# A change to a kernel

A Trainium2 kernel in raw Bass. Each change is traced through the code before it is run; then its result is given, and at the end why.

## The inputs

From the reference program:

~~~python
kernel_name = 'mk_adaln_d1_jaxref_r8_3c0ce7'
~~~

The reference program's inputs, by name, type and shape:

~~~text
L0_attn_hidden_states: float32 [1, 2048, 256]
L0_attn_in_proj_w: float32 [1024, 256]
L0_attn_conv_w: float32 [512, 1, 4]
L0_attn_conv_b: float32 [512]
L0_attn_x_proj_w: float32 [160, 512]
L0_attn_dt_proj_w: float32 [512, 128]
L0_attn_dt_proj_b: float32 [512]
L0_attn_A_log: float32 [512, 16]
L0_attn_D: float32 [512]
L0_attn_out_proj_w: float32 [256, 512]
L0_ffn_gate_w: float32 [64, 256]
L0_ffn_gu_w: float32 [64, 128, 256]
L0_ffn_dp_w: float32 [64, 256, 64]
L0_ffn_sh_gate_w: float32 [64, 256]
L0_ffn_sh_up_w: float32 [64, 256]
L0_ffn_sh_down_w: float32 [256, 64]
L0_ffn_sh_gate1_w: float32 [1, 256]
L0_c: float32 [1, 256]
L0_wmod: float32 [256, 1536]
~~~

## The kernel

This version passes the check below. Parts that the changes do not touch are left out, as marked.

~~~python
from contextlib import ExitStack
import concourse.bass as bass
from concourse import mybir
P = 128
def adaln_mamba_moe(nc, x_in, in_proj, conv_w, conv_b, x_proj, dt_proj, dt_b, a_log, d_skip,
                    out_proj, router, pair_w, cond, wmod, out):
    fp32 = mybir.dt.float32
    bf16 = mybir.dt.bfloat16
    i32 = mybir.dt.int32
    ALU = mybir.AluOpType
    ACT = mybir.ActivationFunctionType
    AX = mybir.AxisListType
    L, H = x_in.shape
    KH = H // P
    DB = conv_b.shape[1]
    TAPS = conv_w.shape[2]
    N = a_log.shape[2]
    R = dt_proj.shape[0]
    E = router.shape[2] - 1
    PAIRS = pair_w.shape[0]
    T = 512
    CH = L // T
    TT = T // P
# ... lines 24 to 38 left out
    ROUND = PIECES + DB
    FREE = 1
    ctx = ExitStack()
    with ctx:
        def sb(name, shape, dt=fp32):
            return ctx.enter_context(nc.sbuf_tensor(name, shape, dt))
        def sem(name):
            return ctx.enter_context(nc.semaphore(name))
# ... lines 47 to 49 left out
        w_xp = sb("w_xp", [P, DB, R + 2 * N])
        w_dt = sb("w_dt", [R, DB * P])
        b_dt = sb("b_dt", [P, DB])
        a_neg = sb("a_neg", [P, DB, N])
        d_sk = sb("d_sk", [P, DB])
        w_out = sb("w_out", [P, DB, H])
        w_rt = sb("w_rt", [P, KH, E + 1])
# ... lines 57 to 60 left out
        c_rep = sb("c_rep", [P, KH, P])
        ones = sb("ones", [P, P])
        mod_col = sb("mod_col", [P, 6 * KH])
        ga_row = sb("ga_row", [P, 1, H])
        gb_col = sb("gb_col", [P, KH])
        gb_tmp = sb("gb_tmp", [P, KH])
        x_tok = [sb(f"x_tok{i}", [P, TT, H]) for i in range(3)]
        x_norm = sb("x_norm", [P, TT, H])
        x_norm_in = sb("x_norm_in", [P, TT, H])
        x_mid = [sb(f"x_mid{i}", [P, TT, H]) for i in range(2)]
# ... lines 71 to 87 left out
        ga_tmp = z_gate[:, 0:1, 0:H]
# ... lines 89 to 95 left out
        w_down = sb("w_down", [P, SLOTS, H])
# ... lines 97 to 113 left out
        bank = [ctx.enter_context(nc.psum_tensor(f"bank{i}", [P, T], fp32)) for i in range(8)]
        gate_ps, up_ps, out_ps = bank[0:2], bank[2], bank[4:6]
        b_ps = bank[3]
        b_ps_first = bank[5]
# ... lines 118 to 128 left out
        def da_bank(p, i, c, e):
            if in_seam(p, i, c, e):
                return bank[5] if p == 1 else bank[3]
            if p == 0:
                return bank[6 + e]
            return bank[1] if i == 0 and e == 0 else bank[6]
# ... lines 135 to 138 left out
        def piece_bank(index):
            if index < PIECES:
                b = (index - KH) % DB if index < KH + DB else index - KH - DB - 1
                return bank[(6, 7, 2, 3)[b]] if KH <= index < KH + DB or KH + DB < index < PIECES - 1 \
                    else bank[5 if index in (1, PIECES - 1) else 4]
            if index < ROUND + PIECES:
                return bank[4]
            return bank[4] if index % ROUND >= PIECES and index % 2 else bank[7]
        def reads(done):
            c, rest = divmod(done, ROUND)
            return c * (PIECES - DB) + min(rest, KH) + max(min(rest, PIECES) - KH - DB, 0)
        def pieces_in_flight(index):
            return 1 if index > ROUND + PIECES and index % ROUND > PIECES else 0
        logits_ps, w_ps = bank[3], bank[5]
        after_logits = logits_ps[:, 0:TT * (E + 1)].rearrange("p (t e) -> p t e", e=E + 1)
        e_val, sh_th = after_logits[:, :, 0:E], after_logits[:, :, E:E + 1]
# ... lines 155 to 160 stand in the diff
        dve_setup = sem("dve_setup")
        dve_setup_steps = sem("dve_setup_steps")
        silu_c_th = sem("silu_c_th")
        silu_c_rep = sem("silu_c_rep")
        mod_ready = sem("mod_ready")
        setup_done = sem("setup_done")
        w_out_gated = sem("w_out_gated")
        zeros_ready = sem("zeros_ready")
        a_ready = sem("a_ready")
        x_arrived = sem("x_arrived")
        x_free = sem("x_free")
        dve_pre = sem("dve_pre")
        dve_post = sem("dve_post")
        xn_ready = sem("xn_ready")
        xn2_ready = sem("xn2_ready")
        xn2T_ready = sem("xn2T_ready")
        piece_ready = sem("piece_ready")
# ... lines 178 to 218 left out
        stored = sem("stored")
        gated = sem("gated")
        attn_ready = sem("attn_ready")
        logits_ready = sem("logits_ready")
        negmax_ready = sem("negmax_ready")
        e_val_ready = sem("e_val_ready")
        wtok_ready = sem("wtok_ready")
        wT_ready = sem("wT_ready")
        w_fm_ready = sem("w_fm_ready")
        w_written = sem("w_written")
        block = ctx.enter_context(nc.Block())
        def wait_alone(eng, signal, value):
            eng.wait_ge(signal, value)
            eng.sem_inc(waits_passed, 1)
        SA, CA, GA, SB, CB, GB = range(6)
        def col(j, k):
# ... lines 235 to 241 stand in the diff
            return slice(0, SH) if is_shared(j) else slice(0, P)
        def at_quarters(eng, p, quarter, piece):
            for k in range(QUARTERS):
                quarter(k // SLOTS, k % SLOTS)
                piece(k)
        @block.sync
        def _(sp):
            sp.sem_inc(stored, FREE)
            sp.dma_start(c_col[:], cond).then_inc(cond_in, 16)
            sp.dma_start(x_tok[0][:], x_in[0:T, :].rearrange("(t p) h -> p t h", p=P)).then_inc(x_arrived, 16)
            for k in range(KH):
# ... lines 253 to 267 stand in the diff
                    .then_inc(x_arrived, 16)
            def write_bc(c):
                sp.wait_ge(piece_read, KH + 2 if c == 0 else reads(c * ROUND + PIECES))
                sp.dma_start(bc_dram[c % 2], bc_low[:]).then_inc(bc_written, 16)
            def load_b(p, i, hf):
                before, body = (p - 1, BODIES - 1) if isinstance(i, int) and i == 0 else (p, i - 1)
                if before > 0 and b_in_psum(before, body):
                    wait_alone(sp, b_ps_ready, b_copies(before, body, hf))
                else:
                    wait_alone(sp, dbu_done[hf], (i + p * BODIES) * 2 + FREE)
                sp.dma_start(b_rep[:, hf, :], bc_dram[p % 2][bass.ds(i * HALVES + hf, 1), :].to_broadcast([P, T])) \
                    .then_inc(b_arrived[hf], 16)
            def load_c(p, i, hf):
                wait_alone(sp, prod_done[hf], (i + p * BODIES) * SLOTS + FREE)
                sp.dma_start(c_repl[:, hf, :],
                             bc_dram[p % 2][bass.ds(i * HALVES + hf + N, 1), :].to_broadcast([P, T])) \
                    .then_inc(c_arrived[hf], 16)
            def load_gate_up(m, j, s):
                if not isinstance(j, int) or j >= SLOTS:
                    sp.wait_ge(up_ready, j - SLOTS + m * PAIRS + 1)
                elif m > 0:
                    sp.wait_ge(up_ready, m * PAIRS - (SLOTS - j) % SLOTS)
                else:
                    sp.wait_ge(conv_ready, 2 * DB)
                sp.dma_start(w_gu[:, s, :], pair_w[bass.ds(j, 1), :, 0:GU].rearrange("a p n -> (a p) n")) \
                    .then_inc(gu_arrived[s], 16)
            def load_down(m, j, s, before):
                wait_alone(sp, pair_done[s], m * LOADS[s] + before + FREE)
                sp.dma_start(w_down[:, s, :], pair_w[bass.ds(j, 1), :, GU:].rearrange("a p n -> (a p) n")) \
                    .then_inc(down_arrived[s], 16)
            def load_routing(m, j, s):
                for e in range(2):
                    sp.dma_start(w_rep[64 * e:64 * e + 64, s, :],
                                 w_dram[m % 2][bass.ds(j * 2 + e, 1), :].to_broadcast([64, T])) \
                        .then_inc(wrep_arrived[s], 16)
            def store(m):
                sp.wait_ge(out_ready, (m + 1) * (TT // 2))
# ... lines 305 to 310 stand in the diff
                scan, moe = p < CH, p > 0
                if p == 0:
                    sp.wait_ge(bc_written, 16)
                if p + 2 < CH:
                    load_x(p + 2)
                def quarter(i, c):
                    loaded = p > 0 and i == 0
                    if scan and c == 0 and not loaded:
                        load_b(p, i, 1)
                    elif scan and c == 2 and not (isinstance(i, int) and i == BODIES - 1):
                        load_b(p, i + 1, 0)
                    if moe and isinstance(i, int) and i == 1 and c == 0:
                        sp.wait_ge(w_written, 16 * (m + 1))
                        for j in range(SLOTS):
                            load_routing(m, j, j)
                    if scan and c % 2 == 0 and not loaded:
                        load_c(p, i, c // 2)
# ... lines 328 to 333 left out
                def piece(k):
                    if k == 26 and p + 1 < CH:
                        write_bc(p + 1)
                    if moe:
# ... lines 338 to 342 left out
                        elif k == 2 and m >= 1:
                            store(m - 1)
                        elif SLOTS < k < 2 * SLOTS:
# ... lines 346 to 349 left out
                at_quarters(sp, p, quarter, piece)
                if p + 1 < CH:
                    sp.wait_ge(bc_written, 16 * (p + 2))
# ... lines 353 to 362 left out
            sp.wait_ge(stored, 16 * CH + FREE)
            sp.wait_ge(w_written, 16 * CH)
            sp.wait_ge(bc_written, 16 * CH)
        @block.gpsimd
        def _(pool):
# ... lines 368 to 373 left out
            def make_dtu(p):
                if p > 0:
                    for signal in dbu_done:
                        pool.wait_ge(signal, p * QUARTERS // HALVES + FREE)
                for half in range(1 if p == 0 else 0, 2):
                    blocks = slice(2 * half, 2 * half + 2)
                    pool.wait_ge(dt_ready, p * DB + 2 * half + 2)
                    nc.gpsimd.tensor_tensor(dtu[:, blocks, :], dt[p % 2][:, blocks, :], u[:, blocks, :],
                                            ALU.mult).then_inc(dtu_ready, 1)
# ... lines 383 to 389 left out
                    d = 2 * r + e
                    pool.wait_ge(scan_done, g * 2 * SLOTS + 2 * c + e + 1 + 2 * FREE)
                    nc.gpsimd.tensor_tensor(prod[:, r, e, :], states[:, hf, d, :], c_repl[:, hf, :],
                                            ALU.mult).then_inc(prod_done[hf], 1)
                    if d == DB - 1:
                        nc.gpsimd.tensor_copy(carry[:, :, bass.ds(i * HALVES + hf, 1)],
                                              states[:, hf, :, T - 1:T]).then_inc(carry_saved[hf], 1)
                    if p > 0:
                        pool.wait_ge(y_started, p)
                        pool.wait_ge(prod_done[hf], g * SLOTS + d + 1 + FREE)
                        nc.gpsimd.tensor_tensor(y[:, d, :], y[:, d, :], prod[:, r, e, :],
                                                ALU.add).then_inc(acc_done, 1)
            def shared_inputs(i):
                pool.wait_ge(b_arrived[1], (i + 1) * 16)
                pool.wait_ge(scan_done, i * 2 * SLOTS + 2 * FREE)
                nc.gpsimd.tensor_tensor(d_bu_shared[:], dtu[:, 2:4, :],
                                        b_rep[:, 1:2, :].to_broadcast([P, 2, T]), ALU.mult) \
# ... lines 407 to 421 stand in the diff
                    if c == 1:
                        shared_inputs(i)
                    quarter(0, i, c)
            for i in range(SHARED, BODIES):
                for c in range(SLOTS):
                    quarter(0, i, c)
            for p in range(1, CH):
                make_dtu(p)
                for i in range(BODIES):
                    for c in range(SLOTS):
                        quarter(p, i, c)
        @block.scalar
        def _(sca):
            sca.wait_ge(cond_in, 16 * (KH + 1))
            nc.scalar.activation(c_th[:], c_col[:], ACT.Tanh, scale=0.5).then_inc(silu_c_th, 1)
            sca.wait_ge(dve_setup, 1)
            def modulate(dst, ps, cj, sj, k, done):
                nc.scalar.activation(dst[:, k, :], ps[:], ACT.Identity, bias=col(sj, k), scale=col(cj, k)) \
                    .then_inc(done, 1)
            def gate_piece(p, k):
                if 1 <= k < 1 + DB:
# ... lines 443 to 447 left out
                    sca.wait_ge(piece_ready, index + 1)
                    nc.scalar.activation(tmp_c[:, b, :], piece_bank(index)[:], ACT.Tanh, scale=0.5) \
                        .then_inc(z_ready, 1)
            def pre_piece(c, k):
                first = c * ROUND
# ... lines 453 to 456 left out
                for b in range(DB):
                    _, tap_slot, _, tanh_slot, _ = conv_slots(c, b)
                    ps = piece_bank(first + KH + b)
# ... lines 460 to 462 left out
                for b in range(DB):
                    _, tap_slot, _, tanh_slot, _ = conv_slots(c, b)
                    ps = piece_bank(first + KH + b)
                    if k == tap_slot:
                        sca.wait_ge(piece_ready, first + KH + b + 1)
# ... lines 468 to 472 left out
                if 6 <= k < 6 + KH:
                    index = first + k - 6
                    sca.wait_ge(piece_ready, index + 1)
                    modulate(h_attn, piece_bank(index), CA, SA, k - 6, piece_read)
                elif k == 18:
                    index = first + KH + DB
                    sca.wait_ge(piece_ready, index + 1)
                    nc.scalar.activation(dt_low[:], piece_bank(index)[:], ACT.Copy).then_inc(piece_read, 1)
                elif 20 <= k < 20 + DB:
                    b = k - 20
                    index = first + KH + DB + 1 + b
                    sca.wait_ge(piece_ready, index + 1)
                    nc.scalar.activation(dt[c % 2][:, b, :], piece_bank(index)[:], ACT.Identity,
                                         bias=b_dt[:, b:b + 1]).then_inc(piece_read, 1)
                elif k == 25:
                    index = first + PIECES - 1
                    if c > 0:
                        sca.wait_ge(bc_written, 16 * c)
                    sca.wait_ge(piece_ready, index + 1)
# ... lines 492 to 499 left out
            def start_y(p):
                sca.wait_ge(gated, p * DB)
                sca.wait_ge(u_ready, (p + 1) * DB)
                for b in range(DB):
                    last = nc.scalar.activation(y[:, b, :], u[:, b, :], ACT.Copy, scale=d_sk[:, b:b + 1])
                last.then_inc(y_started, 1)
            def decay(p, i, c, e):
# ... lines 507 to 509 left out
                nc.scalar.activation(da_bank(p, i, c, e)[:], dt[p % 2][:, d, :], ACT.Exp,
                                     scale=a_neg[:, d, bass.ds(i * HALVES + c // 2, 1)]).then_inc(da_ready, 1)
# ... lines 512 to 518 left out
            def pair_tanh(m, j, q):
# ... lines 520 to 522 left out
                nc.scalar.activation(act[rows, q, :], gate_ps[q][rows, :], ACT.Tanh, scale=0.5).then_inc(th_ready, 1)
# ... lines 524 to 528 left out
            def router(p, k):
# ... lines 530 to 536 left out
                elif k == 2:
# ... lines 538 to 543 left out
            def first_chunk():
                def take_conv(b):
                    ps = piece_bank(KH + b)
                    sca.wait_ge(piece_ready, KH + b + 1)
# ... lines 548 to 556 left out
                for kh in range(KH):
                    sca.wait_ge(piece_ready, kh + 1)
                    modulate(h_attn, piece_bank(kh), CA, SA, kh, piece_read)
                take_conv(0)
                take_conv(1)
                sca.wait_ge(weights_in, NLOAD)
                nc.scalar.activation(a_neg[:], a_neg[:], ACT.Exp).then_inc(a_ready, 1)
# ... lines 564 to 569 left out
                sca.wait_ge(piece_ready, KH + DB + 1)
                nc.scalar.activation(dt_low[:], piece_bank(KH + DB)[:], ACT.Copy).then_inc(piece_read, 1)
                sca.wait_ge(piece_ready, KH + DB + 2)
                nc.scalar.activation(bc_low[:], piece_bank(PIECES - 1)[0:2 * N, :], ACT.Copy).then_inc(piece_read, 1)
                for b in range(DB):
                    sca.wait_ge(piece_ready, KH + DB + 2 + b + 1)
                    nc.scalar.activation(dt[0][:, b, :], piece_bank(KH + DB + 1 + b)[:], ACT.Softplus,
                                         bias=b_dt[:, b:b + 1]).then_inc(dt_ready, 1)
# ... lines 578 to 581 left out
            for p in range(CH + 1):
# ... lines 583 to 590 left out
                def quarter(i, c):
                    if scan and moe and i == 0:
                        if c == 0:
                            decay(p, 0, 2, 1)
                        elif c == 1:
                            decay(p, 0, 3, 0)
                            decay(p, 0, 3, 1)
                        elif c == 3:
# ... lines 599 to 606 left out
                def piece(k):
# ... lines 608 to 611 left out
                    if moe:
                        router(m, k)
# ... lines 614 to 635 left out
                if scan:
                    for k in range(KH):
                        sca.wait_ge(xn2T_ready, p * KH + k + 1)
                        modulate(h_moe, bank[6 + k], CB, SB, k, moe_ready)
# ... lines 640 to 648 left out
        def _(dve):
            v = nc.vector
            def steps(counted, base):
                count = [base]
                def step(ins):
                    ins.then_inc(counted, 1)
                    count[0] += 1
                def sync():
                    dve.wait_ge(counted, count[0])
                return step, sync
            step, sync = steps(dve_setup_steps, 0)
            pre_step, pre_sync = steps(dve_pre, 0)
            post_step, post_sync = steps(dve_post, 0)
            def norm_stats(step, sync, src, first):
                for t in range(TT):
                    step(v.bn_stats(stats[:, first + t, :], src[:, t, :]))
                sync()
                for t in range(TT):
                    step(v.bn_aggr(mean_var[:, first + t, :], stats[:, first + t, :]))
                sync()
            def norm_root(step, sync, first, end):
                cols = slice(first, end)
                step(v.tensor_scalar(var_eps[:, cols], mean_var[:, cols, 1], EPS, None, ALU.add))
                sync()
                step(v.tensor_scalar(newton[:, cols].bitcast(i32), var_eps[:, cols].bitcast(i32), 1, None,
                                     ALU.arith_shift_right))
                sync()
                step(v.tensor_scalar(rstd[:, cols].bitcast(i32), newton[:, cols].bitcast(i32), -1.0, float(0x5F3759DF),
                                     ALU.mult, ALU.add))
                sync()
                for _ in range(3):
                    step(v.tensor_tensor(newton[:, cols], rstd[:, cols], rstd[:, cols], ALU.mult))
                    sync()
                    step(v.scalar_tensor_tensor(newton[:, cols], newton[:, cols], -0.5, var_eps[:, cols],
                                                ALU.mult, ALU.mult))
                    sync()
                    step(v.scalar_tensor_tensor(rstd[:, cols], newton[:, cols], 1.5, rstd[:, cols],
                                                ALU.add, ALU.mult))
                    sync()
            def norm_apply(dst, src, first, ready):
                for t in range(TT):
                    last = v.tensor_scalar(dst[:, t, :], src[:, t, :], mean_var[:, first + t, 0:1],
                                           rstd[:, first + t:first + t + 1], ALU.subtract, ALU.mult)
                last.then_inc(ready, 1)
            def setup():
# ... lines 694 to 698 left out
                step(v.memset(carry[:], 0.0))
                step(v.memset(u_raw[:, :, T:T + TAPS - 1], 0.0))
                step(v.memset(w_tok[:], 0.0))
                step(v.memset(ones[:], 1.0))
                dve.wait_ge(silu_c_th, 1)
                step(v.scalar_tensor_tensor(c_col[:], c_th[:], 1.0, c_col[:], ALU.add, ALU.mult))
                sync()
                step(v.tensor_scalar(c_col[:], c_col[:], 0.5, None, ALU.mult))
                sync()
                for k in range(KH):
                    last = v.tensor_scalar(c_rep[:, k, :], ones[:], c_col[:, k:k + 1], None, ALU.mult)
                last.then_inc(silu_c_rep, 1)
            def setup_attention():
                dve.wait_ge(mod_ready, 1)
                v.tensor_copy(mod_col[:, SA * KH:SA * KH + KH], gate_ps[0][:, SA * KH:SA * KH + KH])
                step(v.tensor_scalar(mod_col[:, CA * KH:CA * KH + KH], gate_ps[0][:, CA * KH:CA * KH + KH],
                                     1.0, None, ALU.add))
                sync()
                dve.wait_ge(conv_in, 16 * 3)
                step(v.tensor_scalar(w_conv[:], w_conv[:], 0.5, None, ALU.mult))
                step(v.tensor_scalar(b_conv[:], b_conv[:], 0.5, None, ALU.mult))
                sync()
                dve.sem_inc(dve_setup, 1)
            def setup_rest():
                dve.wait_ge(a_ready, 1)
                dve.wait_ge(ident_ready, 2)
                for b in range(DB):
# ... lines 726 to 732 stand in the diff
                                     1.0, None, ALU.add))
                g_col = mod_col[:, GB * KH:GB * KH + KH]
                for g, tmp, dst in ((ga_row[:], ga_tmp, ga_row[:]), (g_col, gb_tmp[:], gb_col[:])):
                    step(v.tensor_scalar(tmp, g, 0.0, 2.0, ALU.is_ge, ALU.mult))
                    sync()
                    step(v.scalar_tensor_tensor(dst, g, -1.0, g, ALU.mult, ALU.max))
                    sync()
                    step(v.tensor_scalar(dst, dst, 0.25, None, ALU.max))
                    sync()
                    step(v.scalar_tensor_tensor(dst, tmp, -1.0, dst, ALU.add, ALU.mult))
                sync()
                dve.sem_inc(setup_done, 1)
            def gate_piece(p, k):
                if 1 <= k < 1 + DB:
                    b = k - 1
                    dve.wait_ge(z_ready, p * DB + b + 1)
# ... lines 749 to 751 left out
            def pre_piece(c, k):
# ... lines 753 to 759 left out
                for b in range(DB):
                    _, _, conv_slot, _, u_slot = conv_slots(c, b)
                    ps = piece_bank(c * ROUND + KH + b)
                    if k == conv_slot and c != 1:
                        dve.wait_ge(tap_ready, c * DB + b + 1)
                        for tap in range(TAPS - 1):
                            ins = v.scalar_tensor_tensor(ps[:], u_raw[:, b, tap:tap + T], w_conv[:, b, tap:tap + 1],
                                                         ps[:], ALU.mult, ALU.add)
                            if tap < TAPS - 2:
                                pre_step(ins)
                                pre_sync()
                            else:
                                ins.then_inc(conv_ready, 1)
            def inputs(p, i, c):
# ... lines 774 to 785 left out
                elif r == 0:
# ... lines 787 to 806 left out
            def pair_gate(m, j, q):
                dve.wait_ge(th_ready, j + m * PAIRS + 1)
                rows = rows_of(j)
                v.scalar_tensor_tensor(act[rows, q, :], act[rows, q, :], 1.0, gate_ps[q][rows, :], ALU.add, ALU.mult) \
                    .then_inc(act_ready, 1)
            def pair_up(m, j, q):
# ... lines 813 to 815 left out
                up = gate_ps[q][SH:2 * SH, :] if is_shared(j) else up_ps[:]
                v.tensor_tensor(gate_ps[q][rows, :], act[rows, q, :], up, ALU.mult).then_inc(product_ready, 1)
            def pair_weigh(m, j, s, arrivals):
# ... lines 819 to 824 left out
                v.tensor_tensor(inter[rows, q, :], gate_ps[q][rows, :], w_rep[rows, s, :], ALU.mult).then_inc(inter_ready, 1)
            def finish(m):
                x = x_mid[m % 2]
                for k in range(TT // 2):
                    dve.wait_ge(oT_ready, m * (TT // 2) + k + 1)
                    v.tensor_tensor(x[:, 2 * k:2 * k + 2, :], x[:, 2 * k:2 * k + 2, :],
                                    out_t_ps[k][:].rearrange("p (t h) -> p t h", h=H), ALU.add) \
                        .then_inc(out_ready, 1)
            def gating(p):
# ... lines 834 to 838 left out
                for b in range(DB):
                    v.scalar_tensor_tensor(tmp_c[:, b, :], bank[b][:] if p == 0 else y[:, b, :], 0.5,
                                           z_gate[:, b, :], ALU.mult, ALU.mult).then_inc(gated, 1)
            def next_stats(c):
                dve.wait_ge(xn_ready, c)
                dve.wait_ge(x_arrived, (c + 1) * 16)
                norm_stats(post_step, post_sync, x_tok[c % 3], TT)
            def residual(p):
# ... lines 847 to 849 left out
                for k in range(TT // 2):
                    tiles = slice(2 * k, 2 * k + 2)
                    dve.wait_ge(attn_ready, p * (TT // 2) + k + 1)
                    v.tensor_tensor(x[:, tiles, :], bank[6 + k][:].rearrange("p (t h) -> p t h", h=H),
                                    x_tok[p % 3][:, tiles, :], ALU.add).then_inc(x_free, 1)
# ... lines 855 to 861 left out
                norm_root(post_step, post_sync, 0, 2 * TT if p + 2 < CH else TT)
                norm_apply(x_norm, x, 0, xn2_ready)
            def router(p, k):
# ... lines 865 to 877 left out
                elif k == 1:
# ... lines 879 to 895 left out
            def first_chunk():
                def conv(b):
                    dve.wait_ge(tap_ready, b + 1)
                    ps = piece_bank(KH + b)
                    for tap in range(TAPS - 1):
                        ins = v.scalar_tensor_tensor(ps[:], u_raw[:, b, tap:tap + T], w_conv[:, b, tap:tap + 1],
                                                     ps[:], ALU.mult, ALU.add)
                        if tap < TAPS - 2:
                            pre_step(ins)
                            pre_sync()
                        else:
                            ins.then_inc(conv_ready, 1)
                def silu(b):
                    dve.wait_ge(u_th_ready, b + 1)
                    v.scalar_tensor_tensor(u[:, b, :], tmp_b[:, b, :], 1.0, piece_bank(KH + b)[:], ALU.add, ALU.mult) \
                        .then_inc(u_ready, 1)
                dve.wait_ge(dve_setup_steps, 4)
                v.tensor_copy(u_raw[:, :, 0:TAPS - 1], u_raw[:, :, T:T + TAPS - 1]).then_inc(hist_saved, 1)
                dve.wait_ge(x_arrived, 16)
                norm_stats(pre_step, pre_sync, x_tok[0], TT)
# ... lines 916 to 921 stand in the diff
                    silu(b - 2)
# ... lines 923 to 937 stand in the diff
                scan, moe = p < CH, p > 0
                m = p - 1
                def quarter(i, c):
                    pair = moe and not (isinstance(i, int) and i == 0)
                    j = (i - 1) * SLOTS + c
                    if not moe:
                        inputs(p, i, c)
                        if i > 0 or c > 0:
                            beside(i * SLOTS + c - 1)
                        unit(p, i, c, 0)
                        unit(p, i, c, 1)
                    elif not scan:
                        if pair:
                            pair_gate(m, j, c % 2)
                            pair_up(m, j, c % 2)
                            pair_weigh(m, j, c, i)
                    elif i == 0:
# ... lines 955 to 957 left out
                        elif c < SLOTS - 1:
# ... lines 959 to 964 left out
                    else:
# ... lines 966 to 973 left out
                        elif not (isinstance(i, int) and i == BODIES - 1):
# ... lines 975 to 980 left out
                def beside(k):
                    if moe:
                        router(m, k)
# ... lines 984 to 1011 left out
                for j in late[3:4]:
                    late_pair(m, j)
                if p + 1 < CH:
                    unit(p + 1, 0, 1, 0)
                for j in late[4:]:
                    late_pair(m, j)
                if p + 2 < CH:
                    dve.wait_ge(piece_ready, (p + 1) * ROUND + KH)
                    norm_apply(x_norm_in, x_tok[(p + 2) % 3], TT, xn_ready)
            finish(CH - 1)
        @block.tensor
        def _(pe):
            mm = nc.tensor.matmul
            def setup():
                for signal in pair_done + summed:
                    pe.sem_inc(signal, FREE)
                pe.wait_ge(zeros_ready, 1)
# ... lines 1029 to 1048 stand in the diff
                last.then_inc(mod_ready, 1)
            def piece_free(index):
                done = index - pieces_in_flight(index)
                if done <= 0:
                    return
                c, last = divmod(done - 1, ROUND)
                if KH <= last < KH + DB:
                    pe.wait_ge(u_ready, c * DB + last - KH + 1)
                elif last >= PIECES:
                    pe.wait_ge(z_read, c * DB + last - PIECES + 1)
                else:
                    pe.wait_ge(piece_read, reads(done))
            def in_proj_piece(index, b):
                piece_free(index)
                for kh in range(KH):
                    last = mm(piece_bank(index)[:], w_in[:, kh, b * P:(b + 1) * P], h_attn[:, kh, :],
                              start=(kh == 0), stop=(kh == KH - 1))
                last.then_inc(piece_ready, 1)
# ... lines 1067 to 1069 left out
            def pre_piece(c, k):
                first = c * ROUND
                if 5 <= k < 5 + KH:
                    kh = k - 5
                    index = first + kh
                    piece_free(index)
                    pe.wait_ge(xn_ready, c + 1)
                    for t in range(TT):
                        last = nc.tensor.transpose(piece_bank(index)[:, t * P:(t + 1) * P],
                                                   x_norm_in[:, t, kh * P:(kh + 1) * P], ident[:])
                    last.then_inc(piece_ready, 1)
                for b in range(DB):
                    if k == conv_slots(c, b)[0]:
                        if b == 0:
                            pe.wait_ge(piece_read, reads(first + KH))
                            pe.wait_ge(conv_in, 16 * 3)
                        in_proj_piece(first + KH + b, b)
                    if c == 1 and k == conv_slots(c, b)[2]:
                        pe.wait_ge(tap_ready, c * DB + b + 1)
                        pe.wait_ge(diag_ready, DB * (TAPS - 1))
                        for tap in range(TAPS - 1):
                            last = mm(piece_bank(first + KH + b)[:], conv_diag(b, tap), u_raw[:, b, tap:tap + T],
                                      start=False, stop=(tap == TAPS - 2), skip_group_check=True)
                        last.then_inc(conv_ready, 1)
                if k in (17, 23):
                    index = first + (KH + DB if k == 17 else PIECES - 1)
                    piece_free(index)
                    rows = slice(0, R) if k == 17 else slice(R, R + 2 * N)
                    dst = piece_bank(index)[:] if k == 17 else piece_bank(index)[0:2 * N, :]
                    for b in range(DB):
                        pe.wait_ge(u_ready, c * DB + b + 1)
                        last = mm(dst, w_xp[:, b, rows], u[:, b, :], start=(b == 0), stop=(b == DB - 1))
                    last.then_inc(piece_ready, 1)
                elif 19 <= k < 19 + DB:
                    b = k - 19
                    index = first + KH + DB + 1 + b
                    piece_free(index)
                    pe.wait_ge(piece_read, reads(first + KH + DB + 1))
                    mm(piece_bank(index)[:], w_dt[:, b * P:(b + 1) * P], dt_low[:], start=True, stop=True) \
                        .then_inc(piece_ready, 1)
            def gate(m, j, s, arrivals):
# ... lines 1111 to 1118 left out
                if is_shared(j):
                    for half, done in ((slice(0, T // 2), gate_ready), (slice(T // 2, T), up_ready)):
                        for k in range(KH):
                            last = mm(gate_ps[q][:, half], w_gu[:, s, k * 2 * P:k * 2 * P + P], h_moe[:, k, half],
# ... lines 1123 to 1125 left out
                for k in range(KH):
                    last = mm(gate_ps[q][:], w_gu[:, s, k * 2 * P:k * 2 * P + P], h_moe[:, k, :],
                              start=(k == 0), stop=(k == KH - 1))
                last.then_inc(gate_ready, 1)
            def up(m, j, s):
# ... lines 1131 to 1134 left out
                for k in range(KH):
                    last = mm(up_ps[:], w_gu[:, s, k * 2 * P + P:(k + 1) * 2 * P], h_moe[:, k, :],
                              start=(k == 0), stop=(k == KH - 1))
                last.then_inc(up_ready, 1)
            def down(m, j, s, arrivals):
# ... lines 1140 to 1143 left out
                for k in range(KH):
                    last = mm(out_ps[k][:], w_down[rows, s, k * P:(k + 1) * P], inter[rows, s % 2, :],
# ... lines 1146 to 1150 left out
            def open_sums(banks):
                for ps in banks:
                    mm(ps[:], zeros_bf[:, 0:P], zeros_bf[:], start=True, stop=False, skip_group_check=True)
            def sum_states(i, c):
                hf, r = c // 2, c % 2
                pe.wait_ge(prod_done[hf], i * SLOTS + 2 * r + 2 + FREE)
                for e in range(2):
                    last = mm(bank[2 * r + e][:], ident[:], prod[:, r, e, :], start=False, stop=False,
                              skip_group_check=True)
                last.then_inc(summed[r], 1)
            def out_transposes(m):
                pe.wait_ge(ofm_ready, (m + 1) * KH)
                for t in range(TT):
                    for k in range(KH):
                        last = nc.tensor.transpose(out_t_ps[t // 2][:, (t % 2) * H + k * P:(t % 2) * H + (k + 1) * P],
# ... lines 1166 to 1170 left out
            def attn_out(p):
                if p == 0:
                    pe.wait_ge(w_out_gated, 1)
                for half in range(2):
                    for b in range(DB):
                        pe.wait_ge(gated, p * DB + b + 1)
                        for t in (2 * half, 2 * half + 1):
                            last = mm(bank[6 + half][:, (t % 2) * H:(t % 2 + 1) * H],
                                      tmp_c[:, b, t * P:(t + 1) * P], w_out[:, b, :],
                                      start=(b == 0 and t % 2 == 0), stop=(b == DB - 1), skip_group_check=True)
                    last.then_inc(attn_ready, 1)
            def norm_transposes(p):
                pe.wait_ge(xn2_ready, p + 1)
                for k in range(KH):
                    for t in range(TT):
                        last = nc.tensor.transpose(bank[6 + k][:, t * P:(t + 1) * P],
                                                   x_norm[:, t, k * P:(k + 1) * P], ident[:])
                    last.then_inc(xn2T_ready, 1)
            def router_logits(p):
# ... lines 1190 to 1192 left out
                for t in range(TT):
                    for kh in range(KH):
                        last = mm(logits_ps[:, t * (E + 1):(t + 1) * (E + 1)],
                                  h_moe[:, kh, t * P:(t + 1) * P], w_rt[:, kh, :],
                                  start=(kh == 0), stop=(kh == KH - 1))
                last.then_inc(logits_ready, 1)
            def router(p, k):
                if k == 2:
                    pe.wait_ge(wtok_ready, p + 1)
                    for t in range(TT):
                        last = nc.tensor.transpose(w_ps[0:E + 2, t * P:(t + 1) * P], w_tok[:, t, :], ident[:])
                    last.then_inc(wT_ready, 1)
            def late_down(m, j):
                down(m, j, j % SLOTS, j // SLOTS + 1)
            def late_gate_up(m, j):
                gate(m, j, j % SLOTS, j // SLOTS + 1)
                up(m, j, j % SLOTS)
            def first_chunk():
                def project(b, rows, dst):
                    return mm(dst, w_xp[:, b, rows], u[:, b, :], start=(b == 0), stop=(b == DB - 1))
                for kh in range(KH):
                    pe.wait_ge(xn_ready, 1)
                    for t in range(TT):
# ... lines 1216 to 1221 stand in the diff
                    for kh in range(KH):
# ... lines 1223 to 1228 stand in the diff
                for b in range(DB):
                    pe.wait_ge(u_ready, b + 1)
                    low_done = project(b, slice(0, R), low)
                    if b == DB - 1:
                        low_done.then_inc(piece_ready, 1)
# ... lines 1234 to 1243 stand in the diff
                        .then_inc(piece_ready, 1)
                    if b == 1:
                        pe.wait_ge(piece_read, KH + 2)
                        pe.wait_ge(dve_setup_steps, 4)
                        mm(b_bank(0)[:], ones[0:1, :], bc_low[0:1, :], start=True, stop=True).then_inc(b_ps_ready, 1)
            setup()
            first_chunk()
            pe.wait_ge(setup_done, 1)
            pe.wait_ge(piece_read, KH + 2 + DB)
            for b in range(DB):
                mm(bank[b][:], d_diag[:, b, :], u[:, b, :], start=True, stop=False, skip_group_check=True)
            for p in range(CH + 1):
                scan, moe = p < CH, p > 0
                m = p - 1
                def quarter(i, c):
                    if moe and not (isinstance(i, int) and i == 0):
# ... lines 1260 to 1264 left out
                def piece(k):
                    if moe:
# ... lines 1267 to 1273 left out
                        router(m, k)
                        if k == 1:
                            keep_busy(w_ps, 6)
                        elif k == SLOTS:
# ... lines 1278 to 1281 left out
                            if not scan:
                                keep_busy(bank[7], 14)
# ... lines 1284 to 1290 left out
                if not moe:
                    sum_states(BODIES - 1, SLOTS - 1)
                    keep_busy(bank[4], 14)
# ... lines 1294 to 1306 left out
                if not moe:
                    keep_busy(bank[4], 24)
# ... lines 1309 to 1318 left out
def kernel(**inputs):
# ... lines 1320 to 1329 left out
    E, I2, H = gu.shape
    inner = I2 // 2
    gate = _np.concatenate([gu[:, :inner], a["L0_ffn_sh_gate_w"][None], a["L0_ffn_sh_up_w"][None]])
    up = _np.concatenate([gu[:, inner:], _np.zeros((2, inner, H), gu.dtype)])
    down = _np.concatenate([dp, a["L0_ffn_sh_down_w"][None], _np.zeros((1, H, inner), dp.dtype)])
    pairs = (E + 2) // 2
    def lhs(w):
        return w.reshape(pairs, 128, H // 128, 128).transpose(0, 3, 2, 1)
    gate_up = _np.stack([lhs(gate), lhs(up)], axis=3).reshape(pairs, 128, -1)
    downs = down.transpose(0, 2, 1).reshape(pairs, 128, H)
    arrays = {
        "x_in": _np.ascontiguousarray(a["L0_attn_hidden_states"].reshape(-1, H)),
# ... lines 1342 to 1344 left out
        "x_proj": rows(a["L0_attn_x_proj_w"].T),
        "dt_proj": _np.ascontiguousarray(a["L0_attn_dt_proj_w"].T),
        "dt_b": cols(a["L0_attn_dt_proj_b"]),
        "a_log": rows(a["L0_attn_A_log"]),
        "d_skip": cols(a["L0_attn_D"]),
        "out_proj": rows(a["L0_attn_out_proj_w"].T),
        "router": rows(_np.concatenate([a["L0_ffn_gate_w"], a["L0_ffn_sh_gate1_w"]]).T),
        "pair_w": _np.ascontiguousarray(_np.concatenate([gate_up, downs], axis=2)),
        "cond": cols(a["L0_c"].reshape(-1)),
        "wmod": rows(a["L0_wmod"]),
# ... lines 1355 to 1363 left out
~~~

## The check

Each version is built for the chip and then run in the instruction-level simulator with its race detector on. The run must end, and the outputs must be finite and agree with the reference within bounds. A version can fail by a data race, a semaphore race, a deadlock, NaN or inf, wrong values, a read of memory that it has not written, or a refusal by the build. The simulator fills memory that was never written with NaN and refuses most reads of bytes that still belong to an earlier tile. The race detector takes semaphore waits and drains, with what follows from them, as order. Queue order serves between TensorE's matmuls and transposes, except in the row-tile case below; on another engine it does not order a compute instruction's write after an earlier compute instruction's read, whatever the distance. It also counts as data races, when nothing orders them, two engines on one PSUM bank and 32-partition quadrant, reads included; two matmuls from different row tiles of one tiling mode into one bank and quadrant; and two Pool instructions in which different Q7 cores both read or both write the same 16 partitions, the cores being counted from each operand's start partition. A wait on an engine's compute instruction covers its earlier compute instructions. Most reads of SBUF or PSUM bytes last written under another tensor's name are refused, padding included.

## Change 1, to the kernel above

~~~diff
--- before.py
+++ after.py
@@ -155,6 +155,7 @@
         out_t_ps = (bank[0], bank[2])
         cond_in = sem("cond_in")
         conv_in = sem("conv_in")
+        mod_in = sem("mod_in")
         weights_in = sem("weights_in")
         waits_passed = sem("waits_passed")
         ident_ready = sem("ident_ready")
@@ -235,7 +236,7 @@
             return mod_col[:, j * KH + k:j * KH + k + 1]
         def wmod_sb(k):
             return (y, dtu)[k][:].rearrange("p d t -> p (d t)")[:, 0:6 * H]
-        NLOAD = 16 * (KH + 7)
+        NLOAD = 16 * 7
         def is_shared(j):
             return isinstance(j, int) and j == PAIRS - 1
         def rows_of(j):
@@ -253,15 +254,10 @@
                 sp.dma_start(wmod_sb(k)[:, 0:2 * H], wmod[:, k, 0:2 * H]).then_inc(cond_in, 16)
             for dst, src in [(w_conv, conv_w), (b_conv, conv_b), (w_in, in_proj)]:
                 sp.dma_start(dst[:], src).then_inc(conv_in, 16)
-            for dst, src in [(w_xp, x_proj), (w_dt, dt_proj), (b_dt, dt_b), (a_neg, a_log), (d_sk, d_skip)]:
-                sp.dma_start(dst[:], src).then_inc(weights_in, 16)
             for k in range(KH):
-                sp.dma_start(wmod_sb(k)[:, 2 * H:], wmod[:, k, 2 * H:]).then_inc(weights_in, 16)
-            for dst, src in [(w_out, out_proj), (w_rt, router)]:
-                sp.dma_start(dst[:], src).then_inc(weights_in, 16)
+                sp.dma_start(wmod_sb(k)[:, 2 * H:], wmod[:, k, 2 * H:]).then_inc(mod_in, 16)
             def load_x(c):
-                if c >= 2:
-                    sp.wait_ge(x_arrived, c * 16)
+                sp.wait_ge(x_arrived, c * 16)
                 if c >= 3:
                     sp.wait_ge(x_free, (c - 2) * (TT // 2))
                 sp.dma_start(x_tok[c % 3][:], x_in[bass.ts(c, T), :].rearrange("(t p) h -> p t h", p=P)) \
@@ -305,6 +301,9 @@
                 sp.dma_start(out[bass.ts(m, T), :].rearrange("(t p) h -> p t h", p=P), x_mid[m % 2][:]) \
                     .then_inc(stored, 16)
             load_x(1)
+            for dst, src in [(w_xp, x_proj), (w_dt, dt_proj), (b_dt, dt_b), (a_neg, a_log), (d_sk, d_skip),
+                             (w_out, out_proj), (w_rt, router)]:
+                sp.dma_start(dst[:], src).then_inc(weights_in, 16)
             write_bc(0)
             for p in range(CH + 1):
                 m = p - 1
@@ -407,15 +406,16 @@
                     .then_inc(dbu_shared, 1)
             pool.wait_ge(ident_ready, 2)
             pool.wait_ge(dve_setup, 1)
+            pool.wait_ge(xn_ready, 2)
             for b in range(DB):
                 for tap in range(TAPS - 1):
                     nc.gpsimd.tensor_scalar(conv_diag(b, tap), ident[:], w_conv[:, b, tap:tap + 1], None, ALU.mult) \
                         .then_inc(diag_ready, 1)
+            make_dtu(0)
             pool.wait_ge(setup_done, 1)
             pool.wait_ge(weights_in, NLOAD)
             nc.gpsimd.tensor_tensor(w_out[:], w_out[:], ga_row[:].to_broadcast([P, DB, H]), ALU.mult) \
                 .then_inc(w_out_gated, 1)
-            make_dtu(0)
             pool.wait_ge(dtu_ready, 1)
             for i in range(SHARED):
                 for c in range(SLOTS):
@@ -726,7 +726,7 @@
                     step(v.tensor_scalar(d_diag[:, b, :], ident[:], d_sk[:, b:b + 1], None, ALU.mult))
                 step(v.tensor_scalar(a_neg[:], a_neg[:], -1.0, None, ALU.mult))
                 dve.wait_ge(mod_ready, 2)
-                step(v.tensor_copy(mod_col[:, SB * KH:], gate_ps[0][:, SB * KH:6 * KH]))
+                step(v.tensor_copy(mod_col[:, SB * KH:], gate_ps[1][:, H + SB * KH:H + 6 * KH]))
                 step(v.tensor_copy(ga_row[:, 0, :], gate_ps[1][:, 0:H]))
                 sync()
                 step(v.tensor_scalar(mod_col[:, CB * KH:CB * KH + KH], mod_col[:, CB * KH:CB * KH + KH],
@@ -916,6 +916,12 @@
                 norm_root(pre_step, pre_sync, TT, 2 * TT)
                 norm_apply(x_norm_in, x_tok[0], TT, xn_ready)
                 setup_attention()
+                dve.wait_ge(xn_ready, 1)
+                dve.wait_ge(x_arrived, 2 * 16)
+                norm_stats(pre_step, pre_sync, x_tok[1], TT)
+                norm_root(pre_step, pre_sync, TT, 2 * TT)
+                dve.wait_ge(piece_ready, KH)
+                norm_apply(x_norm_in, x_tok[1], TT, xn_ready)
                 conv(0)
                 conv(1)
                 for b in range(2, DB):
@@ -923,15 +929,9 @@
                     conv(b)
                 silu(DB - 2)
                 silu(DB - 1)
-                dve.wait_ge(xn_ready, 1)
-                dve.wait_ge(x_arrived, 2 * 16)
-                norm_stats(pre_step, pre_sync, x_tok[1], TT)
                 setup_rest()
-                norm_root(pre_step, pre_sync, TT, 2 * TT)
                 dve.wait_ge(dt_ready, 2)
                 v.tensor_tensor(dtu[:, 0:2, :], dt[0][:, 0:2, :], u[:, 0:2, :], ALU.mult).then_inc(dtu_first, 1)
-                dve.wait_ge(piece_ready, KH)
-                norm_apply(x_norm_in, x_tok[1], TT, xn_ready)
             setup()
             first_chunk()
             for p in range(CH + 1):
@@ -1029,20 +1029,23 @@
                 keep_busy(bank[7], 8)
                 pe.wait_ge(cond_in, 16 * (KH + 1))
                 pe.wait_ge(silu_c_rep, 1)
-                modulation(SA, GA).then_inc(mod_ready, 1)
-                keep_busy(bank[7], 8)
+                modulation(SA, GA, gate_ps[0]).then_inc(mod_ready, 1)
+                keep_busy(bank[7], 4)
+                pe.wait_ge(mod_in, 16 * KH)
+                modulation(CB, CB + 1, late_mod)
                 pe.wait_ge(ident_ready, 2)
             def keep_busy(ps, count):
                 for _ in range(count):
                     mm(ps[:], zeros_bf[:, 0:P], zeros_bf[:], start=True, stop=True)
-            def modulation(first, end):
+            def modulation(first, end, dst):
                 for j in range(first * KH, end * KH):
                     for k in range(KH):
-                        last = mm(gate_ps[0][:, j:j + 1], wmod_sb(k)[:, j * P:(j + 1) * P], c_rep[:, k, 0:1],
+                        last = mm(dst[:, j:j + 1], wmod_sb(k)[:, j * P:(j + 1) * P], c_rep[:, k, 0:1],
                                   start=(k == 0), stop=(k == KH - 1))
                 return last
+            late_mod = gate_ps[1][:, H:]
             def modulation_rows():
-                modulation(GB, 6)
+                modulation(GB, 6, late_mod)
                 for k in range(KH):
                     last = mm(gate_ps[1][:, 0:H], c_rep[:, k, :], wmod_sb(k)[:, GA * H:(GA + 1) * H],
                               start=(k == 0), stop=(k == KH - 1))
@@ -1216,6 +1219,7 @@
                         last = nc.tensor.transpose(piece_bank(kh)[:, t * P:(t + 1) * P],
                                                    x_norm_in[:, t, kh * P:(kh + 1) * P], ident[:])
                     last.then_inc(piece_ready, 1)
+                modulation(SB, SB + 1, late_mod)
                 pe.wait_ge(piece_read, KH)
                 pe.wait_ge(conv_in, 16 * 3)
                 for b in range(DB):
@@ -1223,6 +1227,7 @@
                         last = mm(piece_bank(KH + b)[:], w_in[:, kh, b * P:(b + 1) * P], h_attn[:, kh, :],
                                   start=(kh == 0), stop=(kh == KH - 1))
                     last.then_inc(piece_ready, 1)
+                modulation_rows()
                 pe.wait_ge(weights_in, NLOAD)
                 pe.wait_ge(dve_setup, 1)
                 low, bc = piece_bank(KH + DB)[:], piece_bank(PIECES - 1)[0:2 * N, :]
@@ -1234,10 +1239,6 @@
                     bc_done = project(b, slice(R, R + 2 * N), bc)
                     if b == DB - 1:
                         bc_done.then_inc(piece_ready, 1)
-                    elif b < DB - 2:
-                        modulation(SB + b, SB + b + 1)
-                    else:
-                        modulation_rows()
                 pe.wait_ge(piece_read, KH + 1)
                 for b in range(DB):
                     mm(piece_bank(KH + DB + 1 + b)[:], w_dt[:, b * P:(b + 1) * P], dt_low[:], start=True, stop=True) \
~~~

### Trace

1. Hunks in order.
 - New semaphore `mod_in`.
 - `NLOAD` goes from 16*(KH+7) to 112.
 - SP: the second `wmod` part (columns 2H on) now signals `mod_in`. `load_x` waits `x_arrived` for every c. The seven weight loads move behind `load_x(1)`, before `write_bc(0)`.
 - Pool: new wait `xn_ready` 2 before the diagonals. `make_dtu(0)` moves ahead of the `setup_done` wait.
 - DVE: `setup_rest` reads SB, CB, GB from `gate_ps[1][:, H+...]`. Stats, root and apply for chunk 1 move in front of `conv(0)`.
 - PE: `modulation` takes `dst`. CB runs in `setup`, SB after the first transposes, GB and the GA rows after `in_proj`. `late_mod` is bank 1 from column H. `keep_busy` drops to 4. The interleaved modulation leaves the projection loop.

2. Sizes. `wmod_sb(k)` indexes a pair, so KH = 2 and H = 256. `in (6, 7, 2, 3)[b]` gives DB = 4, and T = 512. PIECES is 2+4+1+4+1 = 12, which agrees with `index = first + PIECES - 1` as the bc piece. `late_mod` spans bank 1 columns 256 to 511.

3. Does `setup_rest` read exactly what was written? CB writes j = 8, 9, SB writes 6, 7, and `modulation(GB, 6)` writes 10, 11, so columns 262 to 267 are filled. The read is `H + SB*KH` = 262 up to 268, six columns into `mod_col[:, 6:]`, also six. The indices agree.

4. Do the start flags spoil bank 1? By the Trainium skill's PSUM page, the first matmul of a group clears bits over the whole bank and leaves data alone. Each column is a k=0, k=1 pair issued back to back, and the row group of `modulation_rows` is also k=0, k=1 with no other bank 1 write between. When SB clears bits, the CB sums are finished and nothing adds to them later. No partial sum is lost.

5. Who else touches bank 1 in this window? Pieces 0 and 1 use banks 4 and 5, pieces 2 to 5 use 6, 7, 2, 3, piece 6 uses 4, pieces 7 to 10 use 6, 7, 2, 3, and piece 11 uses 5. `keep_busy` uses 7. The next PE write to bank 1 is `mm(bank[b][:], d_diag...)`, behind `pe.wait_ge(setup_done, 1)`. DVE issues `setup_done` after `sync()` on the copies, so the bank is released. DVE reads bank 1 after `mod_ready` 2, set by the last matmul of `modulation_rows`, which covers CB and SB.
 Bank 0: DVE reads SA and CA after `mod_ready` 1 while PE now writes bank 1 only. The old overlap with bank 0 is gone.

6. Are the `wmod` bytes present when read? SA and CA need columns 0 to 511, under `cond_in` 48. CB onward needs columns 512 to 1535, under `pe.wait_ge(mod_in, 16 * KH)` = 32, the full total of two DMAs. No partial count is used. `c_rep` is behind `silu_c_rep`. `late_mod` is assigned before `setup()` runs, so the closure finds it.

7. Could the earlier `make_dtu(0)` overwrite weights still in use? `wmod_sb(1)` is `dtu` flattened, and `dtu[:, 2:4]` is columns 1024 to 2047, which overlaps CB and GB at 1024 to 1535. The former `setup_done` wait no longer stands in front. Pool now waits `dt_ready` 0*4+2+2 = 4. ACT raises that after `piece_ready` of the dt matmuls, which stand behind `modulation_rows()` in PE's queue. A wait on a PE matmul covers its earlier ones, and the PE page says matmuls complete in program order. The chain orders PE's reads, and through PE's `mod_in` wait also the DMA write, before Pool's write. DVE's `dtu[:, 0:2]` write waits `dt_ready` 2, whose matmul is behind the same reads. `u` and `dt` come through the same chain: PE waited `u_ready` 4 before finishing the low projection.
 `y`, the other weight holder, is first written by `start_y`, after `gated`, far behind this.

8. Removed `setup_done` wait: does Pool still have it for `ga_row`? Yes, `pool.wait_ge(setup_done, 1)` and the `weights_in` wait stand directly before the `w_out` multiply. `dtu_ready` 1 is already Pool's own by then.

9. Chunk 1 norm on DVE. Stats overwrite `mean_var[:, TT:]`, which the first `norm_apply` reads: `dve.wait_ge(xn_ready, 1)` orders that. `x_tok[1]` is covered by `x_arrived` 32. `norm_root` syncs after each step, including the last, so `rstd` is fresh. `x_norm_in` is still read by PE's first transposes: `dve.wait_ge(piece_ready, KH)` = 2 closes it. PE waits `xn_ready` 1 before those transposes, so the increment to 2 comes after PE's waits. Later `next_stats(2)` waits `xn_ready` 2 before touching stats again. `conv` then continues the same `pre_step` counter in order.

10. Cycle check. DVE waits at `piece_ready` 2. PE needs `mod_in` (SP issues it with no wait ahead), `ident_ready` (Pool signals it before its new wait) and `xn_ready` 1 (already issued). `x_arrived` 32 needs `load_x(1)`, which waits only for 16. Pool's `xn_ready` 2 follows from DVE alone. PE then waits `piece_read` 2, from ACT's `modulate`, which needs `dve_setup`, issued in `setup_attention` before the new block. `setup_rest` needs `a_ready` (ACT after `weights_in`) and `mod_ready` 2, with no wait on Pool beyond `ident_ready`. `make_dtu(0)` needs four `dt_ready`, which depend on `silu` of all four blocks, placed before `setup_rest`. PE reaches `w_out_gated` only in `attn_out`. No loop appears.

11. Weights. Seven DMAs give 112 = NLOAD, and ACT, PE and Pool wait for the total. SP issues them before `write_bc(0)` blocks on `piece_read` 4. DVE's `d_sk` and `a_neg` use follows `a_ready`, raised after ACT's `weights_in`. `w_xp` and `w_dt` are read after PE's wait.

12. `x_arrived`: load 1 issues only after 16 is reached and load 2 only after 32, so each threshold has one possible set of increments. The count is stricter than before.

13. Diagonals: `conv_diag`'s storage is left out. Their write only moves later, and the reader waits `diag_ready` at 12. The printed lines give no conflict.

14. Weighing: the riskiest access is Pool's early write of `dtu[:, 2:4]` over the CB and GB weights. It is closed by `pool.wait_ge(dt_ready, p * DB + 2 * half + 2)`, since the dt matmuls queue after `modulation_rows()`. Next is bank 1, closed by `mod_ready` 2 and `setup_done`. The forecast is a pass, with the remaining doubt in unseen aliases.

Verdict before the run: it passes the check (chance of passing: 86 in 100).

### Result

The version passed the check. It also gave the right result on a Trainium2 chip.

## Why change 1 passed

A near version failed with a data race:

~~~text
PsumBankConflict: PSUM bank conflict (core 0): PE WRITE(bank0) and the earlier DVE READ(bank0) both use PSUM bank 0, partitions 0-31, and nothing orders them: the earlier instruction is DVE instruction #36 and engine PE is only synchronized with DVE instructions through #9.
Prior Instruction I-4206 : DVE TensorScalarPtr out=[dt.float32@mod_col_set+2:[[12, 128], [1, 2]]] in=[dt.float32@bank0_set+2:[[512, 128], [1, 2]], 1] op0=AluOpType.add reverse0=False op1=AluOpType.bypass reverse1=False apply_transpose=False is_tensor_scalar_addr=False is_scalar_tensor_tensor=False is_tensor_tensor_scan=False negate_second_output=False  update:S[dve_setup_steps]++1
[cut]
~~~

From that version to this one:

~~~diff
--- before.py
+++ after.py
@@ -727,5 +727,5 @@
                 step(v.tensor_scalar(a_neg[:], a_neg[:], -1.0, None, ALU.mult))
                 dve.wait_ge(mod_ready, 2)
-                step(v.tensor_copy(mod_col[:, SB * KH:], gate_ps[0][:, SB * KH:6 * KH]))
+                step(v.tensor_copy(mod_col[:, SB * KH:], gate_ps[1][:, H + SB * KH:H + 6 * KH]))
                 step(v.tensor_copy(ga_row[:, 0, :], gate_ps[1][:, 0:H]))
                 sync()
@@ -1030,20 +1030,21 @@
                 pe.wait_ge(cond_in, 16 * (KH + 1))
                 pe.wait_ge(silu_c_rep, 1)
-                modulation(SA, GA).then_inc(mod_ready, 1)
+                modulation(SA, GA, gate_ps[0]).then_inc(mod_ready, 1)
                 keep_busy(bank[7], 4)
                 pe.wait_ge(mod_in, 16 * KH)
-                modulation(CB, CB + 1)
+                modulation(CB, CB + 1, late_mod)
                 pe.wait_ge(ident_ready, 2)
             def keep_busy(ps, count):
                 for _ in range(count):
                     mm(ps[:], zeros_bf[:, 0:P], zeros_bf[:], start=True, stop=True)
-            def modulation(first, end):
+            def modulation(first, end, dst):
                 for j in range(first * KH, end * KH):
                     for k in range(KH):
-                        last = mm(gate_ps[0][:, j:j + 1], wmod_sb(k)[:, j * P:(j + 1) * P], c_rep[:, k, 0:1],
+                        last = mm(dst[:, j:j + 1], wmod_sb(k)[:, j * P:(j + 1) * P], c_rep[:, k, 0:1],
                                   start=(k == 0), stop=(k == KH - 1))
                 return last
+            late_mod = gate_ps[1][:, H:]
             def modulation_rows():
-                modulation(GB, 6)
+                modulation(GB, 6, late_mod)
                 for k in range(KH):
                     last = mm(gate_ps[1][:, 0:H], c_rep[:, k, :], wmod_sb(k)[:, GA * H:(GA + 1) * H],
@@ -1219,5 +1220,5 @@
                                                    x_norm_in[:, t, kh * P:(kh + 1) * P], ident[:])
                     last.then_inc(piece_ready, 1)
-                modulation(SB, SB + 1)
+                modulation(SB, SB + 1, late_mod)
                 pe.wait_ge(piece_read, KH)
                 pe.wait_ge(conv_in, 16 * 3)
~~~

The easiest place to break is the modulation moved earlier on TensorE. `modulation(CB, CB + 1, late_mod)` and the SB call now run before `pe.wait_ge(dve_setup, 1)`, while VectorE may still be reading columns SA and CA of `gate_ps[0]`. In the kernel before the change the CB and SB writes went to bank 0 too, but stood behind that wait, and `dve_setup` is raised after `setup_attention` has synced its reads.

The near version sent CB to `gate_ps[0]`. The message names the VectorE read of bank0 at +2, two columns, which is the CA `tensor_scalar`, and says TensorE is synchronized only through DVE instruction #9 while the read is #36. The TensorE writer is not named; it is likely the CB modulation. Different columns do not help: the checker's stated rule and the Trainium skill's PSUM page both forbid two engines in one bank and quadrant at once, reads included.

`late_mod = gate_ps[1][:, H:]` moves the early writes to bank 1. VectorE reads that bank only after `dve.wait_ge(mod_ready, 2)`, raised by the last matmul of `modulation_rows`. TensorE's next printed write there is behind `pe.wait_ge(setup_done, 1)`. Each column's k=0, k=1 pair is finished before another start flag clears the bank's bits, and data stays.

The trace in hindsight. The forecast was right. Step 5 decided it, with steps 3 and 4 for the indices and start flags; step 14 ranked the `dtu` overwrite above the bank conflict that the near version actually met.

Step 5, "while PE now writes bank 1 only", is false: `keep_busy(bank[7], 4)` writes bank 7 and the transposes write banks 4 and 5; bank 0 is what stays untouched. Its "old overlap with bank 0" is false too: before the change the SB, CB and GB writes to bank 0 stood behind `pe.wait_ge(dve_setup, 1)`, so they were already ordered after VectorE's SA and CA reads. Step 10, "follows from DVE alone", is false: the second `xn_ready` also needs `x_arrived` 32 from a DMA and `piece_ready` 2 from TensorE.

Step 13's 12 takes TAPS as 4, the last size of `L0_attn_conv_w`, and `conv_diag`'s storage is left out. Step 7's claim about the first write of `y` and step 10's `ident_ready` signal rest on left-out lines. The simulator pass settles those alias doubts for the checker; the chip run shows a right result.

To carry over. When TensorE work is moved ahead of a wait, check each PSUM bank it writes against other engines' reads that the wait used to order, by bank and quadrant and not by column; a different bank needs its own read and reuse waits.
